# A change to a kernel

A Trainium2 kernel in raw Bass. Each change is traced through the code before it is run; then its result is given, and at the end why.

## The inputs

From the reference program:

~~~python
kernel_name = 'mk_conv_attn_hybrid_d2_conv_nhwc256_r4_ff904c'
~~~

The reference program's inputs, by name, type and shape:

~~~text
x: float32 [2, 16, 16, 64]
L0_conv_in_proj_w: float32 [64, 256]
L0_conv_conv_w: float32 [128, 128, 3, 3]
L0_conv_conv_b: float32 [128]
L0_conv_xproj_w: float32 [192, 128]
L0_conv_dt_w: float32 [4, 128, 16]
L0_conv_dt_b: float32 [4, 128]
L0_conv_A_logs: float32 [4, 128, 16]
L0_conv_Ds: float32 [4, 128]
L0_conv_out_proj_w: float32 [128, 64]
L1_attn_Wq: float32 [64, 64]
L1_attn_bq: float32 [64]
L1_attn_Wk: float32 [64, 64]
L1_attn_bk: float32 [64]
L1_attn_Wv: float32 [64, 64]
L1_attn_bv: float32 [64]
L1_ffn_router_w: float32 [8, 64]
L1_ffn_w1: float32 [8, 682, 64]
L1_ffn_w2: float32 [8, 64, 682]
L1_ffn_w3: float32 [8, 682, 64]
~~~

## The kernel

This version passes the check below. Parts that the changes do not touch are left out, as marked.

~~~python
import concourse.bass as bass
from concourse import mybir
from contextlib import ExitStack
FP32 = mybir.dt.float32
BF16 = mybir.dt.bfloat16
ALU = mybir.AluOpType
ACT = mybir.ActivationFunctionType
AX = mybir.AxisListType
B, H, W, C = 2, 16, 16, 64
L = H * W
T = B * L
P = 128
NT = T // P
D = 2 * C
N = 16
R = 16
K = 4
G = 32
E = 8
HID = 682
BODY = 4
LAG = 4
PAIRS = E // 2
STEPS = -(-2 * HID // P)
SHARED = HID // P
CUT = HID - SHARED * P
GROUPS = SHARED + 1
ORDER = [t for j in range(SHARED) for t in (j, SHARED + 1 + j)] + [SHARED]
TAPS = 9
WARM_UP = 6
GATED = 4 * BODY
QK_AT = 3 * N
DELTA_AT = 11
TIMES_AT = [13, N + 12, 2 * N + 12]
PROJECT_AT = [5, N + 2, 2 * N + 2]
TURN_AT = [1, N - 2, 2 * N - 2, 3 * N - 2]
SCALED = [7, 9, 11, 15,
          N + 1, N + 3, N + 7, N + 9, N + 11, N + 13, N + 15,
          2 * N + 1, 2 * N + 3, 2 * N + 7, 2 * N + 9, 2 * N + 11, 2 * N + 13, 2 * N + 15,
          3 * N + 1, 3 * N + 3, 3 * N + 5, 3 * N + 7, 3 * N + 8, 3 * N + 9, 3 * N + 11, 3 * N + 13, 3 * N + 15]
SCALE_LEAD = 2
ROWS_FROM = 4
LOAD_AT = [N + 4, N + 14, 2 * N + 8, 3 * N + 2]
DIRECT = 3
ROWS = 6
REACH = 3
WIN = P + 4
NEG = -1.0e30
def hybrid_kernel(nc, x_grp, x_chan, x_tok, in_proj, conv_w, conv_b, xproj, dt_wb, a_logs, d_skip,
                  out_proj, w_qkv, w_router, w_up, w_down, out):
    ctx = ExitStack()
    with ctx:
        def sb(name, shape, dt=FP32):
            return ctx.enter_context(nc.sbuf_tensor(name, shape, dt))
        def sem(name):
            return ctx.enter_context(nc.semaphore(name))
        ps = ctx.enter_context(nc.psum_tensor("ps", [P, 8, 512], FP32))
        xg = sb("xg", [B * G, 2 * L])
        xc = sb("xc", [C, T])
        xt = sb("xt", [P, NT, C])
        w_in = sb("w_in", [C, 2 * D])
        w_conv = sb("w_conv", [D, TAPS, D])
        b_conv = sb("b_conv", [D, 1])
        w_xp = sb("w_xp", [D, K // 2, 2 * R + 4 * N])
# ... lines 65 to 67 left out
        w_comb = sb("w_comb", [D, K, D])
        b_dt = sb("b_dt", [D, K])
        a_log = sb("a_log", [D, K * N])
        a_exp = sb("a_exp", [D, K * N])
        a_neg = sb("a_neg", [D, K * N])
        dsk = sb("dsk", [D, K])
        w_out = sb("w_out", [D, C])
        wqkv = sb("wqkv", [C + 1, 3, C])
        w_rt = sb("w_rt", [C, E])
        wup = sb("wup", [2 * C, PAIRS, 2, HID])
        wdn = sb("wdn", [P, PAIRS, STEPS + 1, C])
        ident = sb("ident", [P, P])
        flip = sb("flip", [D, D])
        sel_row = sb("sel_row", [3 * 2 * N, 2 * N], BF16)
        sel_grp = sb("sel_grp", [B * G, B, G, 2])
        band = sb("band", [P, 2, WIN])
        rank = sb("rank", [P, E])
        st_g = sb("st_g", [B * G, 6])
        mr_g = sb("mr_g", [B * G, 2])
        sd_g = sb("sd_g", [B * G, 1])
        mr_c = sb("mr_c", [C, B, 2])
        xn = sb("xn", [C, T])
        xpad = sb("xpad", [D, B, H + 2, W + 2])
        zs = sb("zs", [D, T])
        u = sb("u", [D, K // 2, T])
        d_cross = sb("d_cross", [D, K // 2, D])
# ... lines 94 to 107 left out
        c_rows = nc.dram_tensor("c_rows", (K, N, T), FP32, kind="Internal").ap()
# ... lines 109 to 148 left out
        x_in, xc_in, xt_in, win_in, conv_in, prm_in, qkv_in, out_in = (
            sem(n) for n in ("x_in", "xc_in", "xt_in", "win_in", "conv_in", "prm_in", "qkv_in", "out_in"))
# ... lines 151 to 153 left out
        pool_step = sem("pool_step")
        dve_step = sem("dve_step")
        warm_set = sem("warm_set")
        dt_zero = sem("dt_zero")
        shared_zero = sem("shared_zero")
        pad_zero = sem("pad_zero")
        xp_in, dt_in = sem("xp_in"), sem("dt_in")
        xpT_ready, xpT_kept, comb_ready, comb_kept = (
            sem(n) for n in ("xpT_ready", "xpT_kept", "comb_ready", "comb_kept"))
        left_ready, last_weighted = sem("left_ready"), sem("last_weighted")
        da_zero = sem("da_zero")
        sd_ready, mr_ready, mrc_ready, mrc_copied, xn_ready = (
            sem(n) for n in ("sd_ready", "mr_ready", "mrc_ready", "mrc_copied", "xn_ready"))
        xi_ready, xi_padded, conv_ready, u_ready, turned_ready, z_done = (
            sem(n) for n in ("xi_ready", "xi_padded", "conv_ready", "u_ready", "turned_ready", "z_done"))
        proj_ready, rest_ready, part_kept = (
            sem(n) for n in ("proj_ready", "rest_ready", "part_kept"))
        flip_ready, odd_kept = sem("flip_ready"), sem("odd_kept")
        aexp_ready, aneg_ready, diag_ready = (sem(n) for n in ("aexp_ready", "aneg_ready", "diag_ready"))
        dt_ready, delta_ready, du_ready = (sem(n) for n in ("dt_ready", "delta_ready", "du_ready"))
        b_ready, b_used, c_ready, c_kept, da_ready, scanned, weighted, summed = (
            sem(n) for n in ("b_ready", "b_used", "c_ready", "c_kept", "da_ready", "scanned",
                             "weighted", "summed"))
        bt_ready, bt_kept, dut_ready, dut_kept, scaled_ready = (
            sem(n) for n in ("bt_ready", "bt_kept", "dut_ready", "dut_kept", "scaled_ready"))
# ... lines 179 to 183 left out
        wqkT_ready, wqkT_kept, wqk_ready, wqk_kept, tnT_kept_a = (
            sem(n) for n in ("wqkT_ready", "wqkT_kept", "wqk_ready", "wqk_kept", "tnT_kept_a"))
# ... lines 186 to 197 left out
        def tile_rows(s):
            return min(P, 2 * HID - ORDER[s] * P)
        def row_slot(n):
            return (n - ROWS_FROM) % ROWS
        def row_loads(n):
            return 16 * ((n - ROWS_FROM) // ROWS + 1)
        def groups_through(S):
            return GROUPS * (S // STEPS) + S % STEPS // 2 + 1
        def of_odd(ap, odd):
            return ap.rearrange("p (h o n) -> p h o n", h=K // 2, o=2)[:, :, odd, :]
        block = ctx.enter_context(nc.Block())
        def driven(q):
            return ps[:, BANKS_IN[q], :]
# ... lines 211 to 214 left out
        def states_loop(body):
            for k in range(K):
                for i in range(N // BODY):
                    body(k, i)
        BANK_XP, BANK_C, BANK_Y = 2, 4, 6
        BANKS_DT = (7, 4, 5, 2)
        BANK_TURN = 4
        BANKS_IN = (0, 1, 3, 7)
        BANK_XPT, BANK_COMB = 3, 4
        BANK_WARM = 4
        PRM_IN = 16 * 4
        BANK_H, BANK_O = 0, 6
        @block.sync
        def _(sp):
            sp.dma_start(xg[:], x_grp).then_inc(x_in, 16)
            sp.dma_start(w_xp[:], xproj).then_inc(xp_in, 16)
            sp.dma_start(xc[:], x_chan).then_inc(xc_in, 16)
            sp.dma_start(w_in[:], in_proj).then_inc(win_in, 16)
            sp.dma_start(w_conv[:], conv_w).then_inc(conv_in, 16)
            sp.dma_start(b_conv[:], conv_b).then_inc(prm_in, 16)
            sp.dma_start(a_log[:], a_logs).then_inc(prm_in, 16)
            sp.dma_start(dsk[:], d_skip).then_inc(prm_in, 16)
            sp.dma_start(b_dt[:], dt_wb[R].rearrange("k d -> d k"), allow_slow_non_contiguous=True).then_inc(prm_in, 16)
            sp.dma_start(xt[:], x_tok).then_inc(xt_in, 16)
            sp.dma_start(w_out[:], out_proj).then_inc(out_in, 16)
            sp.dma_start(wqkv[:], w_qkv).then_inc(qkv_in, 16)
            sp.dma_start(w_rt[:], w_router).then_inc(qkv_in, 16)
            def load_up(pair):
                for which in range(2):
                    sp.dma_start(wup[which * C:(which + 1) * C, pair], w_up[:, pair, which]).then_inc(up_in[pair], 16)
            def load_down(pair):
                first, second, to = w_down[2 * pair], w_down[2 * pair + 1], wdn[:, pair]
                own = P - CUT
                full = (HID - own) // P
                last = HID - own - full * P
                for dst, src in (
                        (to[:, 0:SHARED, :], first[0:SHARED * P].rearrange("(j p) c -> p j c", p=P)),
                        (to[0:CUT, SHARED, :], first[SHARED * P:HID]),
                        (to[CUT:P, SHARED + 1, :], second[0:own]),
                        (to[:, SHARED + 2:SHARED + 2 + full, :],
                         second[own:own + full * P].rearrange("(j p) c -> p j c", p=P)),
                        (to[0:last, SHARED + 2 + full, :], second[own + full * P:HID])):
                    sp.dma_start(dst, src).then_inc(down_in[pair], 16)
            sp.wait_ge(shared_zero, 1)
            for k in range(K):
                sp.wait_ge(rows_kept, k + 1)
                sp.dma_start(c_rows[k], cb[N:2 * N]).then_inc(rows_out, 16)
                sp.wait_ge(rows_out, 16 * (k + 1))
                for n in range(max(k * N, ROWS_FROM), (k + 1) * N):
                    if n >= ROWS_FROM + ROWS:
                        sp.wait_ge(weighted, n - ROWS + 1)
                    sp.dma_start(cr[:, row_slot(n)], c_rows[k, n % N:n % N + 1].broadcast_to([P, T])).then_inc(row_in[row_slot(n)], 16)
                    if n in LOAD_AT:
                        load_up(LOAD_AT.index(n))
                        load_down(LOAD_AT.index(n))
            for b in range(B):
                sp.wait_ge(half_ready, b + 1)
                sp.dma_start(out[:, 2 * b:2 * b + 2, :], res[:, 2 * b:2 * b + 2, :]).then_inc(stored, 16)
            sp.wait_ge(stored, 16 * B)
        @block.gpsimd
        def _(pool):
            done = [0]
            def step(ins):
                done[0] += 1
                ins.then_inc(pool_step, 1)
            def wait_steps():
                pool.wait_ge(pool_step, done[0])
# ... lines 282 to 285 left out
            step(nc.gpsimd.memset(minus[:], 0.0))
            wait_steps()
            step(nc.gpsimd.affine_select(out=sel_grp[:], in_=sel_grp[:], compare_op=ALU.not_equal, fill=1.0,
                                         base=0, pattern=[[-G, B], [-1, G], [0, 2]], channel_multiplier=1))
            step(nc.gpsimd.affine_select(out=ident[:], in_=ident[:], compare_op=ALU.not_equal, fill=1.0,
                                         base=0, pattern=[[-1, P]], channel_multiplier=1))
            step(nc.gpsimd.affine_select(out=flip[:], in_=flip[:], compare_op=ALU.not_equal, fill=1.0,
# ... lines 293 to 323 left out
            def body(k, i):
                for q in range(BODY):
                    n = k * N + BODY * i + q
                    if n == K * N - 1:
                        break
                    wait(pool, scanned, n + 1)
                    if n >= ROWS_FROM:
                        pool.wait_ge(row_in[row_slot(n)], row_loads(n))
                    elif q % 2 == 0:
                        pool.wait_ge(c_kept, q // 2 + 1)
                    wait(pool, summed, n - BODY + 1)
                    nc.gpsimd.tensor_tensor(hc[:, q], hs[:, q], cr[:, row_slot(n)] if n >= ROWS_FROM else cs[:, q], ALU.mult).then_inc(weighted, 1)
                    if n in TIMES_AT:
                        times_u(k + 1)
            def by_columns(ap, inner):
                return ap.rearrange(f"p (b {inner}) -> p b w h", b=B, h=H, w=W)
# ... lines 340 to 347 left out
            states_loop(body)
        @block.scalar
        def _(act):
            nc.scalar.preload_act_table_set("sqrt_and_others")
            act.wait_ge(dt_zero, 1)
            for odd in range(2):
                act.dma_start(w_dt[odd * R:(odd + 1) * R].rearrange("r (h o) d -> r h o d", o=2)[:, :, odd],
                              dt_wb[0:R].rearrange("r (h o) d -> r h o d", o=2)[:, :, odd]).then_inc(dt_in, 16)
            act.wait_ge(dve_step, 3)
            nc.scalar.activation(sd_g[:], mr_g[:, 1:2], ACT.Sqrt).then_inc(sd_ready, 1)
            act.wait_ge(xpT_ready, K // 2)
            nc.scalar.activation(w_xpT[:].rearrange("r h c -> r (h c)"), ps[0:2 * R, BANK_XPT, 0:K // 2 * D], ACT.Copy).then_inc(xpT_kept, 1)
            nc.scalar.preload_act_table_set("silu_and_others")
            act.wait_ge(xi_ready, 1)
            act.wait_ge(pad_zero, 1)
            for b in range(B):
                last = nc.scalar.activation(xpad[:, b, 1:H + 1, 1:W + 1],
                                            ps[:, 0, b * L:(b + 1) * L].rearrange("p (h w) -> p h w", h=H), ACT.Copy)
                last.then_inc(xi_padded, 1)
            act.wait_ge(xi_ready, 2)
            nc.scalar.activation(zs[:], ps[:, 1, :], ACT.Silu).then_inc(z_done, 1)
            nc.scalar.preload_act_table_set("exp_and_others")
            act.wait_ge(prm_in, PRM_IN)
            nc.scalar.activation(of_odd(a_exp[:], 0), of_odd(a_log[:], 0), ACT.Exp).then_inc(aexp_ready, 1)
            nc.scalar.preload_act_table_set("silu_and_others")
# ... lines 373 to 384 left out
            def softplus(k):
                act.wait_ge(dt_ready, k + 1)
                nc.scalar.activation(delta[:, k, :], ps[:, BANKS_DT[k], :], ACT.Softplus, bias=b_dt[:, k:k + 1]).then_inc(delta_ready, 1)
# ... lines 388 to 395 left out
                                                scale=b_tok[:, t, k // 2, k % 2 * N + n % N:k % 2 * N + n % N + 1])
                last.then_inc(scaled_ready, 1)
            nc.scalar.preload_act_table_set("softplus")
            softplus(0)
            nc.scalar.preload_act_table_set("exp_and_others")
            def body(k, i):
                if i == 0:
                    act.wait_ge(delta_ready, k + 1)
                    act.wait_ge(aneg_ready, 1 + k % 2)
                for q in range(BODY):
                    n = k * N + BODY * i + q
                    wait(act, scanned, n - BODY + 1)
                    col = BODY * i + q
                    nc.scalar.activation(da[:, q, :, 1:L],
                                         delta[:, k, :].rearrange("p (b l) -> p b l", b=B)[:, :, 1:L], ACT.Exp,
                                         scale=a_neg[:, k * N + col:k * N + col + 1]).then_inc(da_ready, 1)
                    if n == 0:
                        act.wait_ge(left_ready, 1)
                        keep_rows(0)
                    if q % 2 and n < ROWS_FROM:
                        two = slice(q - 1, q + 1)
                        act.wait_ge(c_ready, q // 2 + 1)
                        nc.scalar.activation(cs[:, two], ps[:, BANK_C:BANK_C + 2, :], ACT.Copy).then_inc(c_kept, 1)
                    if n - 1 in TURN_AT:
                        j = TURN_AT.index(n - 1)
                        act.wait_ge(dut_ready, j + 1)
                        nc.scalar.activation(du_tok[:, j % 2].rearrange("p t d -> p (t d)"), ps[:, BANK_TURN if j else BANK_XP, :],
                                             ACT.Copy).then_inc(dut_kept, 1)
                    elif n == 4:
                        act.wait_ge(bt_ready, 2)
                        nc.scalar.activation(b_tok[:].rearrange("p t h n -> p (t h n)"), ps[:, BANK_XP, 0:NT * 4 * N],
                                             ACT.Copy).then_inc(bt_kept, 1)
                    for k_next, first in zip(range(1, K), PROJECT_AT):
                        if n - first in (1, 3, 5):
                            keep_part(k_next, (n - first) // 2)
                    if n + SCALE_LEAD in SCALED:
                        scale_state(n + SCALE_LEAD)
                    if n == 3:
                        act.wait_ge(odd_kept, 2)
                        nc.scalar.activation(of_odd(a_exp[:], 1), of_odd(a_log[:], 1), ACT.Exp).then_inc(aexp_ready, 1)
                    if n == DELTA_AT:
                        nc.scalar.preload_act_table_set("softplus")
                        for k_next in range(1, K):
                            softplus(k_next)
                        nc.scalar.preload_act_table_set("exp_and_others")
                    if n == QK_AT + 1:
                        act.wait_ge(wqkT_ready, 2)
                        nc.scalar.activation(wqkT[:].rearrange("d j c -> d (j c)"), ps[0:C, BANK_XP, 0:2 * (C + 1)],
                                             ACT.Copy).then_inc(wqkT_kept, 1)
                    elif n == QK_AT + 3:
                        act.wait_ge(wqk_ready, 1)
                        nc.scalar.activation(w_qk[:], ps[0:C + 1, BANK_XP, 2 * P:2 * P + C + 1], ACT.Copy,
                                             scale=C ** -0.5).then_inc(wqk_kept, 1)
            act.wait_ge(da_zero, 1)
            states_loop(body)
            nc.scalar.preload_act_table_set("sqrt_and_others")
            act.wait_ge(var_ready, NT)
            nc.scalar.activation(sd[:], mv[:, :, 1], ACT.Sqrt, bias=eps[:]).then_inc(sdt_ready, 1)
            nc.scalar.preload_act_table_set("exp_and_others")
# ... lines 455 to 475 left out
            for pair in range(PAIRS):
                for s in range(STEPS):
                    S = STEPS * pair + s
# ... lines 479 to 496 left out
        def _(dve):
            done = [0]
            def chain(ins):
                done[0] += 1
                ins.then_inc(dve_step, 1)
                dve.wait_ge(dve_step, done[0])
            nc.vector.memset(warm[:], 0.0).then_inc(warm_set, 1)
            nc.vector.memset(w_dt[:], 0.0).then_inc(dt_zero, 1)
            nc.vector.memset(xpad[:], 0.0).then_inc(pad_zero, 1)
            dve.wait_ge(x_in, 16)
            chain(nc.vector.bn_stats(st_g[:], xg[:]))
            chain(nc.vector.bn_aggr(mr_g[:], st_g[:]))
            chain(nc.vector.tensor_scalar(mr_g[:, 1:2], mr_g[:, 1:2], 1e-5, None, ALU.add))
            dve.wait_ge(sd_ready, 1)
            nc.vector.reciprocal(mr_g[:, 1:2], sd_g[:]).then_inc(mr_ready, 1)
            dve.wait_ge(mrc_ready, 1)
            nc.vector.tensor_copy(mr_c[:], ps[0:C, 7, 0:2 * B].rearrange("p (b s) -> p b s", b=B)).then_inc(mrc_copied, 1)
            dve.wait_ge(mrc_copied, 1)
            dve.wait_ge(xc_in, 16)
            for b in range(B):
                last = nc.vector.tensor_scalar(xn[:, b * L:(b + 1) * L], xc[:, b * L:(b + 1) * L], mr_c[:, b, 0:1],
                                               mr_c[:, b, 1:2], ALU.subtract, ALU.mult)
                last.then_inc(xn_ready, 1)
            nc.vector.memset(wdn[:, :, SHARED:SHARED + 2, :], 0.0).then_inc(shared_zero, 1)
            nc.vector.memset(da[:, :, :, 0:1], 0.0).then_inc(da_zero, 1)
            nc.vector.memset(tnT[C:C + 1, :], 1.0).then_inc(tnT_kept, 1)
            nc.vector.memset(v[:, :, C:C + 1], 1.0).then_inc(v_ones, 1)
            dve.wait_ge(comb_ready, K // 2)
            combined = ps[:, BANK_COMB, :].rearrange("c (h o d) -> c h o d", h=K // 2, o=2)
            w_by_half = w_comb[:].rearrange("c (h o) d -> c h o d", o=2)
            nc.vector.tensor_copy(w_by_half[:, :, 0, :], combined[:, :, 0, :]).then_inc(comb_kept, 1)
            nc.vector.tensor_copy(w_by_half[:, :, 1, :], combined[:, :, 1, ::-1]).then_inc(comb_kept, 1)
            dve.wait_ge(prm_in, PRM_IN)
            dve.wait_ge(pool_step, 8)
            for half in range(K // 2):
# ... lines 532 to 534 left out
            def step(ins):
                done[0] += 1
                ins.then_inc(dve_step, 1)
                return done[0]
            def body(k, i):
                if i == 0:
                    dve.wait_ge(du_ready, k + 1)
                def times_b(q):
                    n = k * N + BODY * i + q
                    if n in SCALED:
                        return
                    dve.wait_ge(b_ready, n + 1)
                    nc.vector.tensor_tensor(driven(q), driven(q), du[:, k % 2, :], ALU.mult).then_inc(b_used, 1)
                def scan(q):
                    n = k * N + BODY * i + q
                    dve.wait_ge(da_ready, n + 1)
                    if n in SCALED:
                        dve.wait_ge(b_ready, n + 1)
                    else:
                        dve.wait_ge(b_used, n + 1 - sum(m < n for m in SCALED))
                    wait(dve, weighted, n - BODY + 1)
                    nc.vector.tensor_tensor_scan(hs[:, q, :], da[:, q].rearrange("p b l -> p (b l)"),
                                                 driven(q), 0.0, ALU.mult, ALU.add).then_inc(scanned, 1)
                if k == 0 and i == 1:
                    dve.wait_ge(aexp_ready, 2)
                    nc.vector.tensor_scalar(of_odd(a_neg[:], 1), of_odd(a_exp[:], 1), -1.0, None, ALU.mult).then_inc(aneg_ready, 1)
                times_b(0)
                for q in range(1, BODY):
                    times_b(q)
                    scan(q - 1)
                scan(BODY - 1)
            dve.wait_ge(aexp_ready, 1)
            nc.vector.tensor_scalar(of_odd(a_neg[:], 0), of_odd(a_exp[:], 0), -1.0, None, ALU.mult).then_inc(aneg_ready, 1)
            dve.wait_ge(flip_ready, 1)
            nc.vector.tensor_copy(of_odd(a_log[:], 1), of_odd(ps[:, BANK_Y, 0:K * N], 1)).then_inc(odd_kept, 1)
            nc.vector.tensor_copy(b_dt[:, 1::2], ps[:, BANK_Y, K * N + 1:K * N + K:2]).then_inc(odd_kept, 1)
            dve.wait_ge(proj_ready, 1)
# ... lines 572 to 585 left out
            def over(ap, n):
                return ap.unsqueeze(2).broadcast_to([P, ap.shape[1], n])
# ... lines 588 to 694 left out
            for pair in range(PAIRS):
                for s in range(STEPS):
                    S = STEPS * pair + s
# ... lines 698 to 723 left out
        def _(pe):
            def keep_warm(count, bank=BANK_WARM):
                for _ in range(count):
                    nc.tensor.matmul(ps[:, bank, :], warm[:, 0:P], warm[:], start=True, stop=True)
            pe.wait_ge(warm_set, 1)
            keep_warm(WARM_UP)
            pe.wait_ge(xp_in, 16)
            pe.wait_ge(pool_step, 7)
            for half in range(K // 2):
                nc.tensor.transpose(ps[0:2 * R, BANK_XPT, half * D:(half + 1) * D], w_xp[:, half, 0:2 * R], ident[:]).then_inc(xpT_ready, 1)
            keep_warm(1, 5)
            pe.wait_ge(mr_ready, 1)
            for b in range(B):
                last = nc.tensor.matmul(ps[0:C, 7, 2 * b:2 * b + 2], sel_grp[:, b].rearrange("p g c -> p (g c)"),
                                        mr_g[:], start=True, stop=True)
            last.then_inc(mrc_ready, 1)
            keep_warm(1, 5)
            pe.wait_ge(dt_in, 32)
            pe.wait_ge(xpT_kept, 1)
            for half in range(K // 2):
                nc.tensor.matmul(ps[:, BANK_COMB, 2 * half * D:2 * (half + 1) * D], w_xpT[:, half, :],
                                 w_dt[:, 2 * half:2 * half + 2, :].rearrange("r k d -> r (k d)"), start=True,
                                 stop=True).then_inc(comb_ready, 1)
            pe.wait_ge(xn_ready, B)
            pe.wait_ge(win_in, 16)
            for half in range(2):
                nc.tensor.matmul(ps[:, half, :], w_in[:, half * D:(half + 1) * D], xn[:], start=True,
                                 stop=True).then_inc(xi_ready, 1)
            pe.wait_ge(xi_padded, B)
            pe.wait_ge(conv_in, 16)
            for tap in range(TAPS):
                last = nc.tensor.matmul(ps[:, 2, :], w_conv[:, tap, :],
                                        xpad[:, :, tap // 3:tap // 3 + H, tap % 3:tap % 3 + W],
                                        start=(tap == 0), stop=(tap == TAPS - 1))
            last.then_inc(conv_ready, 1)
            pe.wait_ge(prm_in, PRM_IN)
            pe.wait_ge(pool_step, 8)
            nc.tensor.matmul(ps[:, BANK_Y, 0:K * N], flip[:], a_log[:], start=True, stop=True)
            nc.tensor.matmul(ps[:, BANK_Y, K * N:K * N + K], flip[:], b_dt[:], start=True, stop=True).then_inc(flip_ready, 1)
            def project(k):
                nc.tensor.matmul(ps[0:6 * N, BANK_XP, :], w_rep[:, k, :], u[:, k // 2, :], start=True,
                                 stop=True).then_inc(proj_ready, 1)
            def take_off(k, part):
                pe.wait_ge(part_kept, 3 * k + part)
                nc.tensor.matmul(ps[0:6 * N, BANK_XP, :], minus[:, 6 * N * (part - 1):6 * N * part],
                                 bc[:, k % 2, :], start=False, stop=True, skip_group_check=True).then_inc(rest_ready, 1)
            def dt_product(k):
                nc.tensor.matmul(ps[:, BANKS_DT[k], :], w_comb[:, k, :], u[:, k // 2, :], start=True,
                                 stop=True).then_inc(dt_ready, 1)
            def skip(half):
                nc.tensor.matmul(ps[:, BANK_Y, :], d_cross[:, half, :], u[:, half, :], start=(half == 0), stop=False)
# ... lines 775 to 804 left out
            def body(k, i):
                if i == 0 and k:
                    pe.wait_ge(part_kept, 3 * (k + 1))
                for q in range(BODY):
                    n = k * N + BODY * i + q
                    if n >= BODY:
                        wait(pe, scanned, n - BODY + 1)
                        if n in SCALED:
                            turn_scaled(n)
                        else:
                            spread_b(k, n)
                    if n == 2:
                        pe.wait_ge(c_kept, 1)
                        for p in (q, q + 1):
                            last = nc.tensor.matmul(ps[:, BANK_C + p % 2, :],
                                                    sel_row[:, N + BODY * i + p:N + BODY * i + p + 1].broadcast_to([6 * N, D]),
                                                    bc[:, k % 2, :], start=True, stop=True)
                        last.then_inc(c_ready, 1)
                    if n >= LAG:
                        sum_state(q - LAG, n - LAG)
                    if n in TURN_AT:
                        j = TURN_AT.index(n)
                        if j == 0:
                            pe.wait_ge(rows_kept, 1)
                            pe.wait_ge(left_ready, 1)
                        else:
                            pe.wait_ge(dut_kept, j)
                            pe.wait_ge(delta_ready, 2)
                        turn_du(j)
                    elif n == 2:
                        pe.wait_ge(odd_kept, 2)
                        skip(0)
                    elif n == 3:
                        pe.wait_ge(turned_ready, 1)
                        for half in range(K // 2):
                            b_by_token(half)
                    elif n == 4:
                        skip(1)
                    elif n in PROJECT_AT:
                        pe.wait_ge(bt_kept, 1)
                        if n > N:
                            pe.wait_ge(delta_ready, 4)
                        project(1 + PROJECT_AT.index(n))
                    elif n - 2 in PROJECT_AT:
                        take_off(1 + PROJECT_AT.index(n - 2), 1)
                    elif n - 4 in PROJECT_AT:
                        take_off(1 + PROJECT_AT.index(n - 4), 2)
                    elif n in (6, 8):
                        pe.wait_ge(c_kept, 2)
                        dt_product(n // 2 - 2)
                    elif n == DELTA_AT:
                        pe.wait_ge(part_kept, 6)
                        dt_product(3)
                    elif n == QK_AT:
                        transpose_qk()
                    elif n == QK_AT + 2:
                        merge_qk()
            def transpose_qk():
                pe.wait_ge(part_kept, 3 * K)
                pe.wait_ge(qkv_in, 32)
                for j in range(2):
                    nc.tensor.transpose(ps[0:C, BANK_XP, j * (C + 1):(j + 1) * (C + 1)], wqkv[:, j, :],
                                        ident[0:C + 1, 0:C + 1]).then_inc(wqkT_ready, 1)
            def merge_qk():
                pe.wait_ge(wqkT_kept, 1)
                nc.tensor.matmul(ps[0:C + 1, BANK_XP, 2 * P:2 * P + C + 1], wqkT[:, 0, :], wqkT[:, 1, :], start=True,
                                 stop=True).then_inc(wqk_ready, 1)
            pe.wait_ge(u_ready, 1)
            def direct(bank, column):
                return nc.tensor.matmul(ps[:, bank, :], w_rep[:, 0, column:column + 1].broadcast_to([D, D]), u[:, 0, :],
                                        start=True, stop=True)
            pe.wait_ge(comb_kept, 2)
            pe.wait_ge(mrc_copied, 1)
            dt_product(0)
            pe.wait_ge(pool_step, 13 + 6 * K)
            project(0)
            pe.wait_ge(z_done, 1)
            for n in range(DIRECT):
                direct(BANKS_IN[n], n).then_inc(b_ready, 1)
                if n == 1:
# ... lines 885 to 960 left out
            def ups(pair, s):
                S = STEPS * pair + s
# ... lines 963 to 1009 left out
def kernel(**inputs):
# ... lines 1011 to 1037 left out
    for name, a in laid.items():
        a = _np.ascontiguousarray(a)
        arrays[f"{name}_dram"] = a
        args.append(nc.dram_tensor(f"{name}_dram", a.shape, _mybir.dt.from_np(a.dtype), kind="ExternalInput").ap())
    args.append(nc.dram_tensor("out_dram", (P, NT, C), _mybir.dt.float32, kind="ExternalOutput").ap())
# ... lines 1043 to 1046 left out
~~~

## The check

Each version is built for the chip and then run in the instruction-level simulator with its race detector on. The run must end, and the outputs must be finite and agree with the reference within bounds. A version can fail by a data race, a semaphore race, a deadlock, NaN or inf, wrong values, a read of memory that it has not written, or a refusal by the build. The simulator fills memory that was never written with NaN and refuses most reads of bytes that still belong to an earlier tile. The race detector takes semaphore waits and drains, with what follows from them, as order. Queue order serves between TensorE's matmuls and transposes, except in the row-tile case below; on another engine it does not order a compute instruction's write after an earlier compute instruction's read, whatever the distance. It also counts as data races, when nothing orders them, two engines on one PSUM bank and 32-partition quadrant, reads included; two matmuls from different row tiles of one tiling mode into one bank and quadrant; and two Pool instructions in which different Q7 cores both read or both write the same 16 partitions, the cores being counted from each operand's start partition. A wait on an engine's compute instruction covers its earlier compute instructions. Most reads of SBUF or PSUM bytes last written under another tensor's name are refused, padding included.

## Change 1, to the kernel above

~~~diff
--- before.py
+++ after.py
@@ -28,19 +28,22 @@
 ORDER = [t for j in range(SHARED) for t in (j, SHARED + 1 + j)] + [SHARED]
 TAPS = 9
 WARM_UP = 6
+FOLDS = 5
+FOLD_PAIRS = 3
+Z_AT = 3 * N + 6
 GATED = 4 * BODY
 QK_AT = 3 * N
-DELTA_AT = 11
-TIMES_AT = [13, N + 12, 2 * N + 12]
-PROJECT_AT = [5, N + 2, 2 * N + 2]
-TURN_AT = [1, N - 2, 2 * N - 2, 3 * N - 2]
-SCALED = [7, 9, 11, 15,
-          N + 1, N + 3, N + 7, N + 9, N + 11, N + 13, N + 15,
-          2 * N + 1, 2 * N + 3, 2 * N + 7, 2 * N + 9, 2 * N + 11, 2 * N + 13, 2 * N + 15,
-          3 * N + 1, 3 * N + 3, 3 * N + 5, 3 * N + 7, 3 * N + 8, 3 * N + 9, 3 * N + 11, 3 * N + 13, 3 * N + 15]
+DELTA_AT = 7
+TIMES_AT = [9, N + 2, 2 * N + 2]
+PROJECT_AT = [7, N + 2, 2 * N + 2]
+TURN_AT = [1, N - 1, N + 12, 2 * N + 12]
+SCALED = [11, 13, 15,
+          N + 2, N + 4, N + 6, N + 8, N + 10, N + 12, N + 14,
+          2 * N, 2 * N + 2, 2 * N + 4, 2 * N + 6, 2 * N + 8, 2 * N + 10, 2 * N + 12, 2 * N + 14,
+          3 * N, 3 * N + 2, 3 * N + 4, 3 * N + 6, 3 * N + 8, 3 * N + 10, 3 * N + 11, 3 * N + 13, 3 * N + 15]
 SCALE_LEAD = 2
 ROWS_FROM = 4
-LOAD_AT = [N + 4, N + 14, 2 * N + 8, 3 * N + 2]
+EARLY_PAIRS = 2
 DIRECT = 3
 ROWS = 6
 REACH = 3
@@ -56,7 +59,7 @@
             return ctx.enter_context(nc.semaphore(name))
         ps = ctx.enter_context(nc.psum_tensor("ps", [P, 8, 512], FP32))
         xg = sb("xg", [B * G, 2 * L])
-        xc = sb("xc", [C, T])
+        xc = sb("xc", [2 * C, T + 1])
         xt = sb("xt", [P, NT, C])
         w_in = sb("w_in", [C, 2 * D])
         w_conv = sb("w_conv", [D, TAPS, D])
@@ -71,6 +74,7 @@
         a_exp = sb("a_exp", [D, K * N])
         a_neg = sb("a_neg", [D, K * N])
         dsk = sb("dsk", [D, K])
+        b_rows = sb("b_rows", [K, D])
         w_out = sb("w_out", [D, C])
         wqkv = sb("wqkv", [C + 1, 3, C])
         w_rt = sb("w_rt", [C, E])
@@ -79,15 +83,17 @@
         ident = sb("ident", [P, P])
         flip = sb("flip", [D, D])
         sel_row = sb("sel_row", [3 * 2 * N, 2 * N], BF16)
-        sel_grp = sb("sel_grp", [B * G, B, G, 2])
+        sel_grp = sb("sel_grp", [B * G, B, 2, G, 2])
         band = sb("band", [P, 2, WIN])
         rank = sb("rank", [P, E])
         st_g = sb("st_g", [B * G, 6])
         mr_g = sb("mr_g", [B * G, 2])
         sd_g = sb("sd_g", [B * G, 1])
-        mr_c = sb("mr_c", [C, B, 2])
-        xn = sb("xn", [C, T])
-        xpad = sb("xpad", [D, B, H + 2, W + 2])
+        mr_c = sb("mr_c", [2 * C, B, 2])
+        w_inT = sb("w_inT", [D, C])
+        w_fold = sb("w_fold", [2 * C, FOLDS, D])
+        x_col = sb("x_col", [2 * C, B, H + 2, W + 2])
+        x_row = sb("x_row", [2 * C, B, H + 2, W + 2])
         zs = sb("zs", [D, T])
         u = sb("u", [D, K // 2, T])
         d_cross = sb("d_cross", [D, K // 2, D])
@@ -155,6 +161,8 @@
         dve_step = sem("dve_step")
         warm_set = sem("warm_set")
         dt_zero = sem("dt_zero")
+        conv2_in = sem("conv2_in")
+        edge_zero, col_set, bT_ready, bdt_kept = (sem(n) for n in ("edge_zero", "col_set", "bT_ready", "bdt_kept"))
         shared_zero = sem("shared_zero")
         pad_zero = sem("pad_zero")
         xp_in, dt_in = sem("xp_in"), sem("dt_in")
@@ -164,11 +172,14 @@
         da_zero = sem("da_zero")
         sd_ready, mr_ready, mrc_ready, mrc_copied, xn_ready = (
             sem(n) for n in ("sd_ready", "mr_ready", "mrc_ready", "mrc_copied", "xn_ready"))
-        xi_ready, xi_padded, conv_ready, u_ready, turned_ready, z_done = (
-            sem(n) for n in ("xi_ready", "xi_padded", "conv_ready", "u_ready", "turned_ready", "z_done"))
+        flip_ready = sem("flip_ready")
+        winT_ready, winT_kept, fold_ready, fold_kept, xrow_ready = (
+            sem(n) for n in ("winT_ready", "winT_kept", "fold_ready", "fold_kept", "xrow_ready"))
+        conv_ready, u_ready, turned_ready, z_ready, z_done = (
+            sem(n) for n in ("conv_ready", "u_ready", "turned_ready", "z_ready", "z_done"))
         proj_ready, rest_ready, part_kept = (
             sem(n) for n in ("proj_ready", "rest_ready", "part_kept"))
-        flip_ready, odd_kept = sem("flip_ready"), sem("odd_kept")
+        odd_kept = sem("odd_kept")
         aexp_ready, aneg_ready, diag_ready = (sem(n) for n in ("aexp_ready", "aneg_ready", "diag_ready"))
         dt_ready, delta_ready, du_ready = (sem(n) for n in ("dt_ready", "delta_ready", "du_ready"))
         b_ready, b_used, c_ready, c_kept, da_ready, scanned, weighted, summed = (
@@ -221,20 +232,25 @@
         BANK_TURN = 4
         BANKS_IN = (0, 1, 3, 7)
         BANK_XPT, BANK_COMB = 3, 4
+        BANK_WINT, BANKS_FOLD, BANK_FILL = 6, (0, 5), 2
         BANK_WARM = 4
         PRM_IN = 16 * 4
         BANK_H, BANK_O = 0, 6
         @block.sync
         def _(sp):
+            by_tap = w_conv[:].rearrange("d (y x) o -> d y x o", x=3)
+            conv_by_tap = conv_w.rearrange("d (y x) o -> d y x o", x=3)
             sp.dma_start(xg[:], x_grp).then_inc(x_in, 16)
+            sp.dma_start(by_tap[:, :, 0:2], conv_by_tap[:, :, 0:2]).then_inc(conv_in, 16)
+            sp.wait_ge(edge_zero, 2)
+            sp.dma_start(xc[0:C, 1:T + 1], x_chan).then_inc(xc_in, 16)
             sp.dma_start(w_xp[:], xproj).then_inc(xp_in, 16)
-            sp.dma_start(xc[:], x_chan).then_inc(xc_in, 16)
-            sp.dma_start(w_in[:], in_proj).then_inc(win_in, 16)
-            sp.dma_start(w_conv[:], conv_w).then_inc(conv_in, 16)
+            sp.dma_start(xc[C:2 * C, 0:T], x_chan).then_inc(xc_in, 16)
+            sp.dma_start(by_tap[:, :, 2], conv_by_tap[:, :, 2]).then_inc(conv2_in, 16)
             sp.dma_start(b_conv[:], conv_b).then_inc(prm_in, 16)
             sp.dma_start(a_log[:], a_logs).then_inc(prm_in, 16)
             sp.dma_start(dsk[:], d_skip).then_inc(prm_in, 16)
-            sp.dma_start(b_dt[:], dt_wb[R].rearrange("k d -> d k"), allow_slow_non_contiguous=True).then_inc(prm_in, 16)
+            sp.dma_start(b_rows[:], dt_wb[R]).then_inc(prm_in, 16)
             sp.dma_start(xt[:], x_tok).then_inc(xt_in, 16)
             sp.dma_start(w_out[:], out_proj).then_inc(out_in, 16)
             sp.dma_start(wqkv[:], w_qkv).then_inc(qkv_in, 16)
@@ -255,7 +271,11 @@
                          second[own:own + full * P].rearrange("(j p) c -> p j c", p=P)),
                         (to[0:last, SHARED + 2 + full, :], second[own + full * P:HID])):
                     sp.dma_start(dst, src).then_inc(down_in[pair], 16)
+            for pair in range(EARLY_PAIRS):
+                load_up(pair)
             sp.wait_ge(shared_zero, 1)
+            for pair in range(EARLY_PAIRS):
+                load_down(pair)
             for k in range(K):
                 sp.wait_ge(rows_kept, k + 1)
                 sp.dma_start(c_rows[k], cb[N:2 * N]).then_inc(rows_out, 16)
@@ -264,9 +284,10 @@
                     if n >= ROWS_FROM + ROWS:
                         sp.wait_ge(weighted, n - ROWS + 1)
                     sp.dma_start(cr[:, row_slot(n)], c_rows[k, n % N:n % N + 1].broadcast_to([P, T])).then_inc(row_in[row_slot(n)], 16)
-                    if n in LOAD_AT:
-                        load_up(LOAD_AT.index(n))
-                        load_down(LOAD_AT.index(n))
+                    if N < n <= 2 * N and n % 8 == 4:
+                        load_up(EARLY_PAIRS + (n - N) // 8)
+                    if 2 * N < n <= 3 * N and n % 8 == 4:
+                        load_down(EARLY_PAIRS + (n - 2 * N) // 8)
             for b in range(B):
                 sp.wait_ge(half_ready, b + 1)
                 sp.dma_start(out[:, 2 * b:2 * b + 2, :], res[:, 2 * b:2 * b + 2, :]).then_inc(stored, 16)
@@ -286,7 +307,7 @@
             step(nc.gpsimd.memset(minus[:], 0.0))
             wait_steps()
             step(nc.gpsimd.affine_select(out=sel_grp[:], in_=sel_grp[:], compare_op=ALU.not_equal, fill=1.0,
-                                         base=0, pattern=[[-G, B], [-1, G], [0, 2]], channel_multiplier=1))
+                                         base=0, pattern=[[-G, B], [0, 2], [-1, G], [0, 2]], channel_multiplier=1))
             step(nc.gpsimd.affine_select(out=ident[:], in_=ident[:], compare_op=ALU.not_equal, fill=1.0,
                                          base=0, pattern=[[-1, P]], channel_multiplier=1))
             step(nc.gpsimd.affine_select(out=flip[:], in_=flip[:], compare_op=ALU.not_equal, fill=1.0,
@@ -348,25 +369,25 @@
             states_loop(body)
         @block.scalar
         def _(act):
-            nc.scalar.preload_act_table_set("sqrt_and_others")
+            act.dma_start(w_in[:], in_proj).then_inc(win_in, 16)
             act.wait_ge(dt_zero, 1)
             for odd in range(2):
                 act.dma_start(w_dt[odd * R:(odd + 1) * R].rearrange("r (h o) d -> r h o d", o=2)[:, :, odd],
                               dt_wb[0:R].rearrange("r (h o) d -> r h o d", o=2)[:, :, odd]).then_inc(dt_in, 16)
+            nc.scalar.preload_act_table_set("sqrt_and_others")
             act.wait_ge(dve_step, 3)
             nc.scalar.activation(sd_g[:], mr_g[:, 1:2], ACT.Sqrt).then_inc(sd_ready, 1)
+            act.wait_ge(winT_ready, 1)
+            nc.scalar.activation(w_inT[:], ps[:, BANK_WINT, 0:C], ACT.Copy).then_inc(winT_kept, 1)
+            nc.scalar.preload_act_table_set("exp_and_others")
+            act.wait_ge(fold_ready, 1)
+            nc.scalar.activation(w_fold[:, 0:FOLD_PAIRS].rearrange("p j o -> p (j o)"), ps[:, BANKS_FOLD[0], 0:FOLD_PAIRS * D],
+                                 ACT.Copy).then_inc(fold_kept, 1)
             act.wait_ge(xpT_ready, K // 2)
             nc.scalar.activation(w_xpT[:].rearrange("r h c -> r (h c)"), ps[0:2 * R, BANK_XPT, 0:K // 2 * D], ACT.Copy).then_inc(xpT_kept, 1)
-            nc.scalar.preload_act_table_set("silu_and_others")
-            act.wait_ge(xi_ready, 1)
-            act.wait_ge(pad_zero, 1)
-            for b in range(B):
-                last = nc.scalar.activation(xpad[:, b, 1:H + 1, 1:W + 1],
-                                            ps[:, 0, b * L:(b + 1) * L].rearrange("p (h w) -> p h w", h=H), ACT.Copy)
-                last.then_inc(xi_padded, 1)
-            act.wait_ge(xi_ready, 2)
-            nc.scalar.activation(zs[:], ps[:, 1, :], ACT.Silu).then_inc(z_done, 1)
-            nc.scalar.preload_act_table_set("exp_and_others")
+            act.wait_ge(fold_ready, 2)
+            nc.scalar.activation(w_fold[:, FOLD_PAIRS], ps[:, BANKS_FOLD[1], 0:D], ACT.Copy).then_inc(fold_kept, 1)
+            nc.scalar.activation(w_fold[0:C, FOLD_PAIRS + 1], ps[0:C, BANKS_FOLD[1], D:2 * D], ACT.Copy).then_inc(fold_kept, 1)
             act.wait_ge(prm_in, PRM_IN)
             nc.scalar.activation(of_odd(a_exp[:], 0), of_odd(a_log[:], 0), ACT.Exp).then_inc(aexp_ready, 1)
             nc.scalar.preload_act_table_set("silu_and_others")
@@ -396,6 +417,7 @@
                                                 scale=b_tok[:, t, k // 2, k % 2 * N + n % N:k % 2 * N + n % N + 1])
                 last.then_inc(scaled_ready, 1)
             nc.scalar.preload_act_table_set("softplus")
+            act.wait_ge(bdt_kept, 1)
             softplus(0)
             nc.scalar.preload_act_table_set("exp_and_others")
             def body(k, i):
@@ -448,6 +470,9 @@
                                              scale=C ** -0.5).then_inc(wqk_kept, 1)
             act.wait_ge(da_zero, 1)
             states_loop(body)
+            nc.scalar.preload_act_table_set("silu_and_others")
+            act.wait_ge(z_ready, 1)
+            nc.scalar.activation(zs[:], ps[:, BANK_XP, :], ACT.Silu).then_inc(z_done, 1)
             nc.scalar.preload_act_table_set("sqrt_and_others")
             act.wait_ge(var_ready, NT)
             nc.scalar.activation(sd[:], mv[:, :, 1], ACT.Sqrt, bias=eps[:]).then_inc(sdt_ready, 1)
@@ -501,8 +526,11 @@
                 ins.then_inc(dve_step, 1)
                 dve.wait_ge(dve_step, done[0])
             nc.vector.memset(warm[:], 0.0).then_inc(warm_set, 1)
+            nc.vector.memset(xc[0:C, 0:1], 0.0).then_inc(edge_zero, 1)
+            nc.vector.memset(xc[C:2 * C, T:T + 1], 0.0).then_inc(edge_zero, 1)
             nc.vector.memset(w_dt[:], 0.0).then_inc(dt_zero, 1)
-            nc.vector.memset(xpad[:], 0.0).then_inc(pad_zero, 1)
+            nc.vector.memset(x_col[:], 0.0).then_inc(pad_zero, 1)
+            nc.vector.memset(x_row[:], 0.0).then_inc(pad_zero, 1)
             dve.wait_ge(x_in, 16)
             chain(nc.vector.bn_stats(st_g[:], xg[:]))
             chain(nc.vector.bn_aggr(mr_g[:], st_g[:]))
@@ -510,22 +538,36 @@
             dve.wait_ge(sd_ready, 1)
             nc.vector.reciprocal(mr_g[:, 1:2], sd_g[:]).then_inc(mr_ready, 1)
             dve.wait_ge(mrc_ready, 1)
-            nc.vector.tensor_copy(mr_c[:], ps[0:C, 7, 0:2 * B].rearrange("p (b s) -> p b s", b=B)).then_inc(mrc_copied, 1)
+            nc.vector.tensor_copy(mr_c[:], ps[:, 7, 0:2 * B].rearrange("p (b s) -> p b s", b=B)).then_inc(mrc_copied, 1)
             dve.wait_ge(mrc_copied, 1)
-            dve.wait_ge(xc_in, 16)
-            for b in range(B):
-                last = nc.vector.tensor_scalar(xn[:, b * L:(b + 1) * L], xc[:, b * L:(b + 1) * L], mr_c[:, b, 0:1],
-                                               mr_c[:, b, 1:2], ALU.subtract, ALU.mult)
-                last.then_inc(xn_ready, 1)
+            dve.wait_ge(xc_in, 32)
+            dve.wait_ge(pad_zero, 2)
+            def rows_of_17(b):
+                at = xc[:, b * L:b * L + 1]
+                return bass.AP(tensor=at.tensor, offset=at.offset, ap=[[T + 1, 2 * C], [W, H], [1, W + 1]])
+            for b in range(B):
+                nc.vector.tensor_scalar(x_col[:, b, 1:H + 1, 0:W + 1], rows_of_17(b), mr_c[:, b, 0:1], mr_c[:, b, 1:2],
+                                        ALU.subtract, ALU.mult).then_inc(col_set, 1)
+            dve.wait_ge(col_set, B)
+            nc.vector.memset(x_col[0:C, :, 1:H + 1, 0:1], 0.0).then_inc(xn_ready, 1)
+            nc.vector.memset(x_col[C:2 * C, :, 1:H + 1, W:W + 1], 0.0).then_inc(xn_ready, 1)
+            for b in range(B):
+                for copy in range(2):
+                    half, first = slice(copy * C, (copy + 1) * C), b * L + 1 - copy
+                    last = nc.vector.tensor_scalar(x_row[half, b, 1 - copy:1 - copy + H, 1:W + 1],
+                                                   xc[half, first:first + L].rearrange("p (h w) -> p h w", h=H),
+                                                   mr_c[half, b, 0:1], mr_c[half, b, 1:2], ALU.subtract, ALU.mult)
+                last.then_inc(xrow_ready, 1)
             nc.vector.memset(wdn[:, :, SHARED:SHARED + 2, :], 0.0).then_inc(shared_zero, 1)
             nc.vector.memset(da[:, :, :, 0:1], 0.0).then_inc(da_zero, 1)
             nc.vector.memset(tnT[C:C + 1, :], 1.0).then_inc(tnT_kept, 1)
             nc.vector.memset(v[:, :, C:C + 1], 1.0).then_inc(v_ones, 1)
-            dve.wait_ge(comb_ready, K // 2)
-            combined = ps[:, BANK_COMB, :].rearrange("c (h o d) -> c h o d", h=K // 2, o=2)
-            w_by_half = w_comb[:].rearrange("c (h o) d -> c h o d", o=2)
-            nc.vector.tensor_copy(w_by_half[:, :, 0, :], combined[:, :, 0, :]).then_inc(comb_kept, 1)
-            nc.vector.tensor_copy(w_by_half[:, :, 1, :], combined[:, :, 1, ::-1]).then_inc(comb_kept, 1)
+            def keep_comb(half):
+                at = 2 * half * D
+                nc.vector.tensor_copy(w_comb[:, 2 * half], ps[:, BANK_COMB, at:at + D]).then_inc(comb_kept, 1)
+                nc.vector.tensor_copy(w_comb[:, 2 * half + 1, ::-1], ps[:, BANK_COMB, at + D:at + 2 * D]).then_inc(comb_kept, 1)
+            dve.wait_ge(comb_ready, 1)
+            keep_comb(0)
             dve.wait_ge(prm_in, PRM_IN)
             dve.wait_ge(pool_step, 8)
             for half in range(K // 2):
@@ -565,6 +607,10 @@
                 scan(BODY - 1)
             dve.wait_ge(aexp_ready, 1)
             nc.vector.tensor_scalar(of_odd(a_neg[:], 0), of_odd(a_exp[:], 0), -1.0, None, ALU.mult).then_inc(aneg_ready, 1)
+            dve.wait_ge(bT_ready, 1)
+            nc.vector.tensor_copy(b_dt[:], ps[:, BANK_Y, 0:K]).then_inc(bdt_kept, 1)
+            dve.wait_ge(comb_ready, 2)
+            keep_comb(1)
             dve.wait_ge(flip_ready, 1)
             nc.vector.tensor_copy(of_odd(a_log[:], 1), of_odd(ps[:, BANK_Y, 0:K * N], 1)).then_inc(odd_kept, 1)
             nc.vector.tensor_copy(b_dt[:, 1::2], ps[:, BANK_Y, K * N + 1:K * N + K:2]).then_inc(odd_kept, 1)
@@ -727,39 +773,47 @@
                     nc.tensor.matmul(ps[:, bank, :], warm[:, 0:P], warm[:], start=True, stop=True)
             pe.wait_ge(warm_set, 1)
             keep_warm(WARM_UP)
-            pe.wait_ge(xp_in, 16)
+            pe.wait_ge(win_in, 16)
             pe.wait_ge(pool_step, 7)
-            for half in range(K // 2):
-                nc.tensor.transpose(ps[0:2 * R, BANK_XPT, half * D:(half + 1) * D], w_xp[:, half, 0:2 * R], ident[:]).then_inc(xpT_ready, 1)
-            keep_warm(1, 5)
+            nc.tensor.transpose(ps[:, BANK_WINT, 0:C], w_in[:, 0:D], ident[0:C, 0:C]).then_inc(winT_ready, 1)
+            keep_warm(3, BANK_FILL)
             pe.wait_ge(mr_ready, 1)
             for b in range(B):
-                last = nc.tensor.matmul(ps[0:C, 7, 2 * b:2 * b + 2], sel_grp[:, b].rearrange("p g c -> p (g c)"),
-                                        mr_g[:], start=True, stop=True)
+                last = nc.tensor.matmul(ps[:, 7, 2 * b:2 * b + 2], sel_grp[:, b].rearrange("p a g c -> p (a g c)"), mr_g[:],
+                                        start=True, stop=True)
             last.then_inc(mrc_ready, 1)
-            keep_warm(1, 5)
-            pe.wait_ge(dt_in, 32)
-            pe.wait_ge(xpT_kept, 1)
-            for half in range(K // 2):
+            def fold(bank, copy, taps, n):
+                return nc.tensor.matmul(ps[copy * C:(copy + 1) * C, bank, 0:n * D], w_inT[:], w_conv[:, taps, :], start=True, stop=True)
+            def combine(half):
                 nc.tensor.matmul(ps[:, BANK_COMB, 2 * half * D:2 * (half + 1) * D], w_xpT[:, half, :],
                                  w_dt[:, 2 * half:2 * half + 2, :].rearrange("r k d -> r (k d)"), start=True,
                                  stop=True).then_inc(comb_ready, 1)
+            pe.wait_ge(winT_kept, 1)
+            pe.wait_ge(conv_in, 16)
+            fold(BANKS_FOLD[0], 0, slice(0, TAPS, 3), FOLD_PAIRS)
+            fold(BANKS_FOLD[0], 1, slice(1, TAPS, 3), FOLD_PAIRS).then_inc(fold_ready, 1)
+            pe.wait_ge(xp_in, 16)
+            for half in range(K // 2):
+                nc.tensor.transpose(ps[0:2 * R, BANK_XPT, half * D:(half + 1) * D], w_xp[:, half, 0:2 * R], ident[:]).then_inc(xpT_ready, 1)
+            pe.wait_ge(conv2_in, 16)
+            fold(BANKS_FOLD[1], 0, slice(2, TAPS, 6), 2)
+            fold(BANKS_FOLD[1], 1, slice(5, 6), 1).then_inc(fold_ready, 1)
+            pe.wait_ge(dt_in, 32)
+            pe.wait_ge(xpT_kept, 1)
+            combine(0)
             pe.wait_ge(xn_ready, B)
-            pe.wait_ge(win_in, 16)
-            for half in range(2):
-                nc.tensor.matmul(ps[:, half, :], w_in[:, half * D:(half + 1) * D], xn[:], start=True,
-                                 stop=True).then_inc(xi_ready, 1)
-            pe.wait_ge(xi_padded, B)
-            pe.wait_ge(conv_in, 16)
-            for tap in range(TAPS):
-                last = nc.tensor.matmul(ps[:, 2, :], w_conv[:, tap, :],
-                                        xpad[:, :, tap // 3:tap // 3 + H, tap % 3:tap % 3 + W],
-                                        start=(tap == 0), stop=(tap == TAPS - 1))
+            pe.wait_ge(fold_kept, 1)
+            for y in range(FOLD_PAIRS):
+                nc.tensor.matmul(ps[:, 2, :], w_fold[:, y, :], x_col[:, :, y:y + H, 0:W], start=(y == 0), stop=False)
+            pe.wait_ge(fold_kept, 3)
+            nc.tensor.matmul(ps[:, 2, :], w_fold[0:C, FOLD_PAIRS + 1, :], x_col[0:C, :, 2:2 + H, 2:2 + W], start=False, stop=False)
+            pe.wait_ge(xrow_ready, B)
+            last = nc.tensor.matmul(ps[:, 2, :], w_fold[:, FOLD_PAIRS, :], x_row[:, :, 0:H, 2:2 + W], start=False, stop=True)
             last.then_inc(conv_ready, 1)
             pe.wait_ge(prm_in, PRM_IN)
-            pe.wait_ge(pool_step, 8)
-            nc.tensor.matmul(ps[:, BANK_Y, 0:K * N], flip[:], a_log[:], start=True, stop=True)
-            nc.tensor.matmul(ps[:, BANK_Y, K * N:K * N + K], flip[:], b_dt[:], start=True, stop=True).then_inc(flip_ready, 1)
+            nc.tensor.matmul(ps[:, BANK_Y, 0:K], b_rows[:], ident[0:K, 0:K], start=True, stop=True).then_inc(bT_ready, 1)
+            pe.wait_ge(comb_kept, 2)
+            combine(1)
             def project(k):
                 nc.tensor.matmul(ps[0:6 * N, BANK_XP, :], w_rep[:, k, :], u[:, k // 2, :], start=True,
                                  stop=True).then_inc(proj_ready, 1)
@@ -841,24 +895,27 @@
                     elif n == 4:
                         skip(1)
                     elif n in PROJECT_AT:
-                        pe.wait_ge(bt_kept, 1)
-                        if n > N:
-                            pe.wait_ge(delta_ready, 4)
+                        pe.wait_ge(delta_ready, 4)
                         project(1 + PROJECT_AT.index(n))
                     elif n - 2 in PROJECT_AT:
                         take_off(1 + PROJECT_AT.index(n - 2), 1)
                     elif n - 4 in PROJECT_AT:
                         take_off(1 + PROJECT_AT.index(n - 4), 2)
-                    elif n in (6, 8):
+                    elif n == 5:
                         pe.wait_ge(c_kept, 2)
-                        dt_product(n // 2 - 2)
-                    elif n == DELTA_AT:
-                        pe.wait_ge(part_kept, 6)
+                        dt_product(1)
+                        dt_product(2)
+                    elif n == 6:
+                        pe.wait_ge(bt_kept, 1)
                         dt_product(3)
                     elif n == QK_AT:
                         transpose_qk()
                     elif n == QK_AT + 2:
                         merge_qk()
+                    elif n == Z_AT:
+                        pe.wait_ge(wqk_kept, 1)
+                        nc.tensor.matmul(ps[:, BANK_XP, :], w_in[:, D:2 * D], x_col[0:C, :, 1:1 + H, 1:1 + W], start=True,
+                                         stop=True).then_inc(z_ready, 1)
             def transpose_qk():
                 pe.wait_ge(part_kept, 3 * K)
                 pe.wait_ge(qkv_in, 32)
@@ -876,9 +933,14 @@
             pe.wait_ge(comb_kept, 2)
             pe.wait_ge(mrc_copied, 1)
             dt_product(0)
+            pe.wait_ge(bdt_kept, 1)
+            pe.wait_ge(pool_step, 8)
+            nc.tensor.matmul(ps[:, BANK_Y, 0:K * N], flip[:], a_log[:], start=True, stop=True)
+            nc.tensor.matmul(ps[:, BANK_Y, K * N:K * N + K], flip[:], b_dt[:], start=True, stop=True).then_inc(flip_ready, 1)
             pe.wait_ge(pool_step, 13 + 6 * K)
             project(0)
-            pe.wait_ge(z_done, 1)
+            pe.wait_ge(comb_kept, 4)
+            pe.wait_ge(bdt_kept, 1)
             for n in range(DIRECT):
                 direct(BANKS_IN[n], n).then_inc(b_ready, 1)
                 if n == 1:
~~~

### Trace

1. Hunks, in order.
   - Constants: SCALED, PROJECT_AT, TURN_AT, TIMES_AT and DELTA_AT shift. LOAD_AT gives way to EARLY_PAIRS, and FOLDS, FOLD_PAIRS and Z_AT are new.
   - Buffers: xc becomes [128, 513]; b_rows, w_inT, w_fold, x_col and x_row are new; xn and xpad go; sel_grp doubles.
   - Semaphores: conv2_in, edge_zero, col_set, bT_ready, bdt_kept, winT_*, fold_*, xrow_ready, z_ready.
   - SP: split w_conv load, two copies of x, bias rows, early expert weights.
   - Pool: sel_grp pattern.
   - ACT: w_in load, w_inT and w_fold copies; zs moves behind the loop.
   - DVE: x_col and x_row built, w_comb kept by halves, b_dt copied from bank 6.
   - PE: folded convolution (banks 0, 5, 2), bias transpose, flip moved, dt products at n=5 and 6, z at n=54.

2. Tap arithmetic. `slice(0, TAPS, 3)` gives taps 0,3,6 on partitions 0-63 and `slice(1, TAPS, 3)` gives 1,4,7 on 64-127. So `w_fold[:, y]` holds 3y over 3y+1. Bank 5 takes taps 2,8 below and tap 5 above, so slot 3 is 2 over 5 and `w_fold[0:C, 4]` is 8. All nine taps appear once. The first fold is 384 columns, inside one bank. conv_in brings x=0,1 and conv2_in x=2, each waited before use. `w_fold[C:2*C, 4]` is unwritten, but its only reader takes `[0:C]`.

3. x_col. The lower xc holds x from column 1, so `rows_of_17` puts x[h, j-1] at j, the usual padding, with j=0 zeroed afterwards. The upper xc holds x from 0, which is padded column j+1. Reading `0:W` gives x=0 below and x=1 above. The last element for b=1 is 256+240+16=512, the last of 513. The edge bytes are memset; SP waits `edge_zero, 2` before its x loads, and DVE waits `xc_in, 32`, which orders the memsets too. Tap 8 reads column 17, zero from the memset.

4. x_row. Lower: rows 1-16, columns 1-16; rows 0-15 with columns 2-17 give tap 2. Upper: x sits one row higher, so the same window is tap 5. Are zero and fill ordered on DVE? `dve.wait_ge(pad_zero, 2)` precedes both, and `col_set, B` precedes the two column memsets. xn_ready reaches 2=B and xrow_ready reaches 2. Those close the PE reads.

5. Statistics. The sel_grp pattern [-G,B],[0,2],[-1,G],[0,2] selects p = 32b+g in both copies, giving 128 output rows. It has four free dimensions, the count the Trainium skill gives for an operand in its SBUF page. mr_c has 128 partitions, and `mrc_copied` is waited before it is read.

6. PSUM banks at start-up. w_in transposes into bank 6; ACT copies it, and PE waits `winT_kept` before anything else there. Bank 0 is read by ACT under fold_kept 1, bank 5 under fold_kept 2 and 3, both waited before later writers. Fillers use bank 2 before the convolution, whose y=0 matmul has `start=True`. The K=64 matmul in that group is not a sibling row tile of the K=128 ones: the tiling mode differs, and all are on one queue.

7. Bank 4 by halves. combine(0), comb_ready 1, DVE copies both of its parts, comb_kept 2, then combine(1), comb_ready 2, copies to 4. PE waits `comb_kept, 4` before the direct phase, and dt_product(0) needs only part 0. The reversed destination equals the old reversed source.

8. Bias. prm_in still gets four loads, 64. `b_rows` transposed by `ident[0:K, 0:K]` gives [128,4] in bank 6. DVE copies it, bdt_kept 1. PE waits that and then flips in bank 6. DVE writes `b_dt[:, 1::2]` only after flip_ready. Could softplus(0) race with that write? It reads column 0; the write hits columns 1 and 3. The odd softplus calls at n=7 follow `act.wait_ge(odd_kept, 2)` at n=3.
   Cycle test: DVE waits bT_ready, comb_ready 2, flip_ready; PE issues bT, waits comb_kept 2 (DVE gave it earlier), combines, waits bdt_kept, flips. No cycle appears.

9. Loop start. n=5: c_kept 2 comes from ACT at n=3, so banks 4 and 5 are free for dt 1 and 2. n=6: bt_kept from ACT at n=4 frees bank 2 for dt 3. n=7: project(1) waits delta_ready 4. ACT reaches its softplus calls at n=7 needing `scanned` 4, and PE has already supplied b through n=7. So this does not lock.
   Parts: ACT at 8, 10, 12 against take_off at 9 and 11; each waits on an earlier step of the other.

10. Middle. TURN at 15, 28, 44; ACT copies at 16, 29, 45. First scaled of k=1 is 18, handled at ACT n=16 after the copy; before the change 17 was handled at 15 after a copy at 15, the same spacing. du_tok[0] is replaced at 29, after PE consumed state 15. times_u runs at n=9, 18 and 34: du[:,0] is replaced at 18 under scanned 19, after state 15, and du[:,1] at 34, after state 31. Bank 4 at n=15 is free by delta_ready 2. scale_state, turn_scaled and times_u are left out; their internal waits are not judged.

11. SP. `load_up` at n=20 and 28 gives pairs 2 and 3; `load_down` at 36 and 44 gives 2 and 3. Pairs 0 and 1 go early, down loads after shared_zero. Rows for k=1 need rows_kept 2, likely from ACT near n=12, while SP waits at most weighted 10 before that. No lock.

12. z at n=54. No earlier elif catches 54. PE waits `wqk_kept, 1`, given by ACT at n=51, so bank 2 is free. The operands are `w_in[:, D:2*D]` and the interior of x_col, and column 0 is outside that window. ACT waits z_ready after its loop and writes zs, z_done 1.
    Who waits z_done now? The printed PE wait is removed; it formerly ordered zs before every b_ready. The tail reader of zs is in lines 588 to 694, left out, as are later PE users of bank 2. A reader with no z_done wait would race, and a wait placed before the DVE loop would lock. The printed lines decide neither.

13. Weighing. The printed geometry, counts and bank hand-overs all close. The riskiest printed access is the overlapping `rows_of_17` read, closed by `dve.wait_ge(xc_in, 32)`. The open item is the late zs, whose reader is not printed; a race there is the main way this could fail. The forecast is a pass with that reserve.

Verdict before the run: it passes the check (chance of passing: 73 in 100).

### Result

The version passed the check. It also gave the right result on a Trainium2 chip.

## Why change 1 passed

A near version failed with a data race:

~~~text
PsumBankConflict: PSUM bank conflict (core 0): Activation READ(ps) and the earlier PE WRITE(ps) both use PSUM bank 5, partitions 0-31, and nothing orders them: the earlier instruction is PE instruction #61 and engine Activation is only synchronized with PE instructions through #58.
Prior Instruction I-1915 :  PE Matmult out=[dt.float32@ps_set+2560:[[4096, 128], [1, 512]]] in=[dt.float32@u_set+512:[[1024, 128], [1, 512]], dt.float32@w_comb_set+256:[[512, 128], [1, 128]]] start_tensor_calc=True stop_tensor_calc=True tile_size=(128, 128) tile_position=(0, 0)  update:S[dt_ready]++1
[cut]
~~~

From that version to this one:

~~~diff
--- before.py
+++ after.py
@@ -905,8 +905,8 @@
                         pe.wait_ge(c_kept, 2)
                         dt_product(1)
+                        dt_product(2)
+                    elif n == 6:
                         pe.wait_ge(bt_kept, 1)
                         dt_product(3)
-                    elif n == 6:
-                        dt_product(2)
                     elif n == QK_AT:
                         transpose_qk()
~~~

The risk lies in which product each count of `dt_ready` stands for. `softplus(k)` waits only `act.wait_ge(dt_ready, k + 1)` and then reads `BANKS_DT[k]`, with `BANKS_DT = (7, 4, 5, 2)`. This is safe only if PE issues the products in the order of k. The change does so: product 0 before the loop, then `dt_product(1)` and `dt_product(2)` at n=5, and `dt_product(3)` at n=6, giving counts 1, 2, 3, 4. The TensorE page says matmuls complete in program order, so count 3 means bank 5 is written.

The near version issued `dt_product(3)` at n=5 and `dt_product(2)` at n=6. Count 3 then came from product 3, in bank 2, while `softplus(2)` read bank 5. The message names PE #61 writing bank 5 from `u_set+512` and `w_comb_set+256`: half 1, k=2, so product 2. Activation was ordered only through #58, likely product 3. The reader is likely `softplus(2)`. The message supplies the bank-conflict rule, and the PSUM page agrees that two engines on one bank and quadrant collide. The count mismatch comes from the code.

The trace in hindsight. The forecast was right. Step 9 came nearest: it placed products 1 and 2 at n=5 and 3 at n=6 and checked that banks 4, 5 and 2 were free, but it did not match counts 2, 3 and 4 of `dt_ready` to `softplus(k)`. Step 13 ranked the `rows_of_17` read as riskiest; the near run shows the product order was a place to break. Steps 10 and 12 rested partly on left-out code, and step 11's "near n=12", which should be n=8, on the unprinted `keep_rows`. The pass settles for the simulator, and the right result on the chip supports, the doubts over the reader of `zs` and later users of bank 2.

To carry over. When products that raise one shared counter are rescheduled, match each count to the product it stands for: a consumer that waits for k + 1 and reads product k's PSUM bank needs them issued in the order of k.
